# A change to a kernel

A Trainium2 kernel in Tile for eight cores. Each change is traced through the code before it is run; then its result is given, and at the end why.

## The inputs

From the reference program:

~~~python
kernel_name = 'mk_adj_seq_d1_adj_r2_ac45ef'
_drawn_inputs = setup_float32
def setup_float32(seed: int=0):
    np.random.seed(seed)
    _w = jnp.asarray
    def _rec_inputs():
        import jax
        import jax.numpy as jnp
        _gk = jax.random.key(0)
        x = -0.0005207 + 1.001 * jax.random.normal(jax.random.fold_in(_gk, 1), (8, 2048, 128), jnp.float32)
        _w = (1.0 + jnp.arange(2048, dtype=jnp.float32)) ** (-0.5)
        _w = _w / _w.mean()
        _pij = jnp.clip(0.000976562 * _w[:, None] * _w[None, :], 0.0, 1.0)
        _a = jax.random.uniform(jax.random.fold_in(_gk, 2), (8, 2048, 2048)) < _pij
        _a = jnp.logical_or(_a, jnp.eye(2048, dtype=bool))
        _af = _a.astype(jnp.float32)
        _af = _af * jax.random.uniform(jax.random.fold_in(_gk, 3), (8, 2048, 2048), jnp.float32, 0.05, 1)
        adj = _af
        return (x, adj)
    x, adj = _rec_inputs()
    def _L0_gnn_setup():
        import jax, jax.numpy as jnp
        import numpy as np
        ALPHA = 0.2
        key = jax.random.key(0)
        ks = jax.random.split(key, 6)
        B, N, F_IN, F_OUT = (4, 2048, 128, 128)
        return {'input': jax.random.normal(ks[0], (B, N, F_IN), dtype=jnp.float32), 'adj': jax.random.uniform(ks[1], (B, N, N), dtype=jnp.float32), 'W': jax.random.normal(ks[2], (F_IN, F_OUT), dtype=jnp.float32) * (np.sqrt(2.0) / np.sqrt(F_IN)), 'a1': jax.random.normal(ks[3], (F_OUT, 1), dtype=jnp.float32) * 0.1, 'a2': jax.random.normal(ks[4], (F_OUT, 1), dtype=jnp.float32) * 0.1, 'bias': jax.random.normal(ks[5], (N, F_OUT), dtype=jnp.float32) * 0.02}
    _L0_gnn_all = _L0_gnn_setup()
    _L0_gnn_in = {k: v for k, v in _L0_gnn_all.items() if k in ('W', 'a1', 'a2', 'bias')}
    del _L0_gnn_all
    return {'x': x, 'adj': adj, 'L0_gnn_W': _L0_gnn_in['W'], 'L0_gnn_a1': _L0_gnn_in['a1'], 'L0_gnn_a2': _L0_gnn_in['a2'], 'L0_gnn_bias': _L0_gnn_in['bias']}
def setup_float32(seed=0):
    import zlib
    import numpy as np
    out = dict(_drawn_inputs(seed))
    spreads = {}
    factors = {'L0_gnn_a1': 3.197, 'L0_gnn_a2': 2.793, 'L0_gnn_bias': 2.837}
    for name, (base, spread) in spreads.items():
        noise = np.random.default_rng([zlib.crc32(name.encode()), seed]).standard_normal(out[name].shape)
        drawn = base * np.exp(spread * noise) if base else spread * noise
        out[name] = jnp.asarray(drawn.astype(out[name].dtype))
    for name, factor in factors.items():
        out[name] = (out[name] * factor).astype(out[name].dtype)
    return out
def setup_inputs():
    return {k: jnp.asarray(v).astype(jnp.bfloat16) for k, v in setup_float32(0).items()}
~~~

## The kernel

This version passes the check below.

~~~python
from contextlib import ExitStack
from concourse import mybir, bass
from concourse.masks import make_identity
from concourse.replica_groups import get_cc_xor_peer_info
B, N, F = 8, 2048, 128
P = 128
NT = N // P
NC, CW = 4, 512
BF = mybir.dt.bfloat16
FH = mybir.dt.float16
F32 = mybir.dt.float32
ACT = mybir.ActivationFunctionType
ALU = mybir.AluOpType
AX = mybir.AxisListType
ET = mybir.EngineType
KIND = "RRTRTTRTTTTTTTTT"
ADD = "BMPDMPBPPDMMDPPP"
XHAT = "DAADADADDDDDDDDD"
ORDER = ("u0 u1 f0 h0 u2 p0 u4 s0 u3 t1 u6 d3 t3 u5 p1 u10 z0 p2 r0 p3 t6 u7 r1 x0 u8 x1 r2 x2 p4 p5 r3 p6 s6 x3 u14 u11 r4 u9 "
         "x4 r5 p7 d9 z6 p8 x5 u13 r7 r6 x6 p9 r8 x7 x8 p10 u12 p11 r9 d12 x9 p12 u15 p13 r10 r11 x10 r12 x11 p14 r13 x12 x13 p15 r14 x14 z15 r15 x15")
POOL = "m1 a2 m4 a2 a5 a5 m10 a7 a8 a7 m11 a8 a14 a13 a14 a13 a15 a15"
GATE = [-1, -1, -1, 0, 0, 1, 3, 3, 5, 7, 9, 9, 9, 9]
BIAS_AFTER, PRE_AFTER = 1, 10
UBUFS, HALVED = 7, 2
Z_MAX = 1e25
def input_shard_spec():
    return {
        "x": (("core_a", "core_b", "hbm"), None, None),
        "adj": (("core_a", "core_b", "hbm"), None, None),
    }
def safe_y(tc, nc, epool, wpool, spool, adj_v, xT, hj, wsp, f2, ident, wz, y, scratch, base_rows):
    H = N // 2
    f1 = [epool.tile([P, H], F32, name=f"f1f{h}", tag="u") for h in range(2)]
    for c in range(4):
        for h in range(2):
            nc.tensor.matmul(y[c][:], lhsT=wsp[:, 0, h:h + 1].to_broadcast([P, P]), rhs=xT[:, 512 * c:512 * c + 512],
                             start=(h == 0), stop=(h == 1))
        nc.vector.tensor_copy(out=f1[c // 2][:, 512 * (c % 2):512 * (c % 2) + 512], in_=y[c][:])
    for c in range(4):
        base_rows(c, True)
    rows = epool.tile([P, NT, P], BF, name="rows", tag="u")
    e = [epool.tile([P, H], F32, name=f"ef{h}", tag="u") for h in range(2)]
    Pt = wpool.tile([P, N], BF, name="Pf", tag="Pt", bufs=5)
    m = spool.tile([P, 4], F32, name="m")
    z = spool.tile([P, 4], F32, name="zf")
    g = spool.tile([P, 1], F32, name="gf")
    xs = spool.tile([P, F], BF, name="xsf")
    xh = spool.tile([P, F], BF, name="xf", bufs=1)
    with tc.For_i(0, NT, 1) as i:
        nc.scalar.dma_start(out=rows[:], in_=adj_v[:, :, bass.ds(i * P, P)])
        nc.vector.tensor_copy(out=g[:], in_=f2[:, bass.ds(i, 1)])
        nc.vector.tensor_copy(out=xs[:], in_=hj[:, bass.ds(i * F, F)])
        for h in range(2):
            nc.vector.tensor_scalar(out=e[h][:], in0=f1[h][:], scalar1=g[:], scalar2=None, op0=ALU.add)
            nc.vector.scalar_tensor_tensor(out=e[h][:], in0=e[h][:], scalar=0.2, in1=e[h][:], op0=ALU.mult, op1=ALU.max)
            a = scratch[:].bitcast(BF)
            for t in range(8):
                nc.tensor.transpose(a[:, t * P:(t + 1) * P], rows[:, 8 * h + t, :], ident[:])
            nc.vector.tensor_tensor(out=e[h][:], in0=a, in1=e[h][:], op=ALU.mult)
            nc.vector.tensor_reduce(out=m[:, h:h + 1], in_=e[h][:], axis=AX.X, op=ALU.max)
        nc.vector.tensor_tensor(out=m[:, 2:3], in0=m[:, 0:1], in1=m[:, 1:2], op=ALU.max)
        nc.vector.tensor_scalar(out=m[:, 3:4], in0=m[:, 2:3], scalar1=-1.0, scalar2=None, op0=ALU.mult)
        for h in range(2):
            nc.scalar.activation(out=Pt[:, H * h:H * h + H], in_=e[h][:], func=ACT.Exp, bias=m[:, 3:4], accum_out=z[:, h:h + 1])
        nc.vector.tensor_tensor(out=z[:, 2:3], in0=z[:, 0:1], in1=z[:, 1:2], op=ALU.add)
        nc.vector.reciprocal(out=z[:, 3:4], in_=z[:, 2:3])
        nc.vector.tensor_scalar(out=xh[:], in0=xs[:], scalar1=z[:, 3:4], scalar2=None, op0=ALU.mult)
        for c in range(4):
            for k in range(4):
                nc.tensor.matmul(y[c][:, k * P:(k + 1) * P], lhsT=Pt[:, 512 * c + k:512 * c + 512:4], rhs=xh[:],
                                 start=False, stop=False, skip_group_check=True)
    for c in range(4):
        nc.tensor.matmul(y[c][:], lhsT=wz[:, 0:P], rhs=wz[:], start=False, stop=True, skip_group_check=True)
def kernel(tc, ins, outs):
    nc = tc.nc
    x, adj = ins["x"], ins["adj"]
    W, a1, a2, bias = ins["L0_gnn_W"], ins["L0_gnn_a1"], ins["L0_gnn_a2"], ins["L0_gnn_bias"]
    out = outs[0]
    with ExitStack() as stack:
        cpool = stack.enter_context(tc.sbuf_pool(name="const", bufs=1))
        epool = stack.enter_context(tc.sbuf_pool(name="ework", bufs=UBUFS))
        wpool = stack.enter_context(tc.sbuf_pool(name="work", bufs=3))
        spool = stack.enter_context(tc.sbuf_pool(name="small", bufs=4))
        yps = stack.enter_context(tc.psum_pool(name="yps", bufs=1))
        psum = ExitStack()
        aps = psum.enter_context(tc.psum_pool(name="aps", bufs=2))
        xT = cpool.tile([P, N], BF, name="xT")
        hj = cpool.tile([P, NT, F], BF, name="hj")
        Wsb = cpool.tile([P, F], BF, name="Wsb")
        a12 = cpool.tile([P, 2], BF, name="a12")
        bi = cpool.tile([P, NT, F], BF, name="bi")
        adj_v = adj[0].rearrange("(t p) j -> p t j", p=P)
        loads, col = [], {}
        for k in range(NT):
            last = next((l for l in reversed(loads) if l[0] == "R"), None)
            if KIND[k] == "R" and last is not None and len(last[1]) == 1:
                last[1].append(k)
                continue
            loads.append((KIND[k], [k], sum(1 if l[0] == "T" else 2 for l in loads)))
        adj_sb = {}
        for i, (kind, tiles, c0) in enumerate(loads):
            tl = cpool.tile([P, N * len(tiles)], BF, name=f"adj{i}")
            for h, k in enumerate(tiles):
                adj_sb[k], col[k] = tl, c0 + h
        def load(i):
            kind, tiles, c0 = loads[i]
            src = adj[0][:, P * c0:P * (c0 + len(tiles))]
            dst = adj_sb[tiles[0]]
            if kind == "T":
                return nc.sync.dma_start_transpose(out=dst[:], in_=src)
            return nc.sync.dma_start(out=dst[:].rearrange("p (t w) -> p t w", t=NT), in_=src.rearrange("(t p) j -> p t j", p=P))
        nc.sync.dma_start(out=Wsb[:], in_=W[:, :])
        nc.sync.dma_start_transpose(out=xT[:], in_=x[0])
        nc.scalar.dma_start(out=a12[:, 0:1], in_=a1[:, :])
        nc.gpsimd.dma_start(out=a12[:, 1:2], in_=a2[:, :])
        ident = cpool.tile([P, P], BF, name="ident")
        make_identity(nc, ident[:])
        f08 = cpool.tile([P, N], FH, name="f08")
        f02 = cpool.tile([P, N], FH, name="f02")
        f12 = cpool.tile([P, NT, 3], F32, name="f12")
        f2 = f12[:, :, 1]
        f2n = f12[:, :, 2]
        wz = cpool.tile([P, 512], BF, name="wz")
        identh = cpool.tile([P, P], FH, name="identh")
        f1s = cpool.tile([P, NT], F32, name="f1s")
        dg = cpool.tile([P, NT, P], BF, name="dg")
        zr = cpool.tile([P, 2 * NT, 2], F32, name="zr")
        zs = cpool.tile([P, 1], F32, name="zs")
        wact = cpool.tile([P, 1], F32, name="wact")
        wa = cpool.tile([P, 3], F32, name="wa")
        WT = cpool.tile([P, F], BF, name="WT")
        wsp = cpool.tile([P, 3, 2], BF, name="wsp")
        ones = cpool.tile([P, 1], F32, name="ones")
        flg = cpool.tile([1, 1], mybir.dt.int32, name="flg")
        every = cpool.tile([P, B, NT * F], BF, name="every")
        sync_on = lambda d, m: tc.add_manual_dep(
            d.ins, m.ins.name, mybir.DependencyInfo(mybir.DependencyClass.Sync, mybir.DependencyReason.DATA), reason="pace the loads")
        with tc.manual_schedule(engines={ET.PE, ET.DVE, ET.Activation, ET.Pool, ET.SP}):
            for i in range(len(loads)):
                if GATE[i] < 0:
                    load(i)
            nc.vector.memset(wz[:], 0.0)
            nc.vector.tensor_copy(out=identh[:], in_=ident[:])
            nc.scalar.activation(out=wact[:], in_=wz[:, 0:1], func=ACT.Exp)
            warm = aps.tile([P, 512], F32, name="warm", tag="aT")
            def warm_mm(n, w=512):
                for _ in range(n):
                    nc.tensor.matmul(warm[:, 0:w], lhsT=wz[:, 0:P], rhs=wz[:, 0:w], start=True, stop=True)
            warm_mm(4)
            wt_ps = yps.tile([P, F], BF, name="wt_ps", tag="y0")
            nc.tensor.transpose(wt_ps[:], Wsb[:], ident[:])
            warm_mm(2)
            nc.vector.tensor_copy(out=WT[:], in_=wt_ps[:])
            wa_ps = yps.tile([P, 2], F32, name="wa_ps", tag="y1")
            nc.tensor.matmul(wa_ps[:], lhsT=WT[:], rhs=a12[:], start=True, stop=True)
            warm_mm(3)
            nc.vector.tensor_copy(out=wa[:, 0:2], in_=wa_ps[:])
            nc.vector.tensor_scalar(out=wa[:, 2:3], in0=wa_ps[:, 1:2], scalar1=-0.8, scalar2=None, op0=ALU.mult)
            nc.vector.tensor_copy(out=wsp[:, :, 0], in_=wa[:])
            nc.vector.tensor_tensor(out=wsp[:, :, 1], in0=wa[:], in1=wsp[:, :, 0], op=ALU.subtract)
            f2_ps = aps.tile([P, NT, 3, 2], F32, name="f2_ps", tag="aT")
            f1_ps = [yps.tile([P, 512], F32, name=f"f1_{c}", tag=f"y{(c + 2) % 4}") for c in range(4)]
            for c in range(4):
                for h in range(2):
                    nc.tensor.matmul(f1_ps[c][:], lhsT=wsp[:, 0, h:h + 1].to_broadcast([P, P]), rhs=xT[:, 512 * c:512 * c + 512],
                                     start=(h == 0), stop=(h == 1))
                if c == 1:
                    for jt in range(NT):
                        nc.tensor.matmul(f2_ps[:, jt], lhsT=xT[:, P * jt:P * jt + P], rhs=wsp[:], start=True, stop=True)
            def evac(eng, dst, c, scale):
                if eng is nc.vector:
                    eng.tensor_scalar(out=dst[:, 512 * c:512 * c + 512], in0=f1_ps[c][:], scalar1=scale, scalar2=None, op0=ALU.mult)
                else:
                    eng.activation(out=dst[:, 512 * c:512 * c + 512], in_=f1_ps[c][:], func=ACT.Copy, scale=scale)
            evac(nc.vector, f08, 0, 0.8)
            for c in range(1, 4):
                evac(nc.scalar, f08, c, 0.8)
            nc.vector.tensor_reduce(out=f12[:], in_=f2_ps[:], axis=AX.X, op=ALU.add)
            if "B" in ADD:
                nc.gpsimd.tensor_scalar(out=f1s[:], in0=f12[:, :, 0], scalar1=0.2, scalar2=None, op0=ALU.mult)
                for h in range(2):
                    nc.gpsimd.tensor_tensor(out=dg[:, 8 * h:8 * h + 8, :], in0=ident[:].unsqueeze(1).to_broadcast([P, 8, P]),
                                            in1=f1s[:, 8 * h:8 * h + 8].unsqueeze(2).to_broadcast([P, 8, P]), op=ALU.mult)
            nc.gpsimd.memset(ones[:], 1.0)
            us, ss, aTs, Pts, xhs, halves = {}, {}, {}, {}, {}, {}
            def st_u(jt, sl=slice(0, N)):
                c = col[jt]
                if jt not in us:
                    us[jt] = epool.tile([P, N], FH, name="u", tag="u")
                nc.vector.tensor_scalar(out=us[jt][:, sl], in0=f08[:, sl], scalar1=f2n[:, c:c + 1], scalar2=f2[:, c:c + 1],
                                        op0=ALU.max, op1=ALU.add)
            def st_l(jt):
                us[jt] = epool.tile([P, N], FH, name="u", tag="u")
                nc.scalar.activation(out=us[jt][:], in_=f08[:], func=ACT.Prelu, scale=1.25, bias=f12[:, col[jt], 1:2], alpha=0.2)
            def st_a(jt):
                h = halves[jt] = halves.get(jt, -1) + 1
                sl = slice(1024 * h, 1024 * h + 1024)
                nc.gpsimd.tensor_tensor(out=us[jt][:, sl], in0=us[jt][:, sl], in1=f02[:, sl], op=ALU.add)
            def st_d(jt):
                nc.vector.tensor_tensor(out=us[jt][:], in0=us[jt][:], in1=f02[:], op=ALU.add)
            def st_dma(jt):
                nc.gpsimd.dma_start(out=us[jt][:], in_=f02[:], accum_op=ALU.add)
            def block(jt, t):
                _, tiles, c0 = next(l for l in loads if jt in l[1])
                o = P * (len(tiles) * t + col[jt] - c0)
                return adj_sb[jt][:, o:o + P]
            def st_t(jt):
                if KIND[jt] == "T":
                    aTs[jt] = adj_sb[jt][:]
                elif jt not in aTs:
                    aT = aps.tile([P, N], BF, name="aT", tag="aT")
                    for t in range(NT):
                        nc.tensor.transpose(aT[:, t * P:(t + 1) * P], block(jt, t), ident[:])
                    aTs[jt] = aT[:]
            def st_m(jt):
                s = ss[jt] = wpool.tile([P, N], FH, name="s")
                for sl in parts(jt):
                    m = nc.vector.tensor_tensor(out=s[:, sl], in0=aTs[jt][:, sl], in1=us[jt][:, sl], op=ALU.mult)
                for i, after in enumerate(GATE):
                    if after == jt:
                        sync_on(load(i), m)
                if jt == BIAS_AFTER:
                    d = nc.sync.dma_start(out=bi[:].rearrange("p (c k) f -> p c (k f)", c=4),
                                          in_=bias[:, :].rearrange("(c p k) f -> p c (k f)", c=4, k=4))
                    sync_on(d, m)
            def st_e(jt):
                Pt = Pts[jt] = wpool.tile([P, N], BF, name="Pt", tag="Pt", bufs=5)
                for h, sl in enumerate(parts(jt)):
                    nc.scalar.activation(out=Pt[:, sl], in_=ss[jt][:, sl], func=ACT.Exp,
                                         accum_out=zr[:, NT + jt, 0:1] if jt < NT - 1 else zh[:, jt, h:h + 1])
            zh = cpool.tile([P, NT, 2], F32, name="zh")
            def parts(jt):
                return [slice(0, N)] if jt < NT - 1 else [slice(0, N // 2), slice(N // 2, N)]
            def st_s(jt):
                Pt = Pts[jt] = wpool.tile([P, N], BF, name="Pt", tag="Pt", bufs=5)
                for h in range(2):
                    ps = aps.tile([P, 1024], F32, name="sB", tag="aT")
                    for c in range(2):
                        o = 1024 * h + 512 * c
                        nc.tensor.matmul(ps[:, 512 * c:512 * c + 512], lhsT=identh[:], rhs=ss[jt][:, o:o + 512],
                                         start=True, stop=False, skip_group_check=True)
                        for t in range(4):
                            k = 8 * h + 4 * c + t
                            nc.tensor.matmul(ps[:, 512 * c + P * t:512 * c + P * t + P], lhsT=block(jt, k), rhs=dg[:, k, :],
                                             start=False, stop=(t == 3), skip_group_check=True)
                    nc.scalar.activation(out=Pt[:, 1024 * h:1024 * h + 1024], in_=ps[:], func=ACT.Exp, accum_out=zh[:, jt, h:h + 1])
            def st_z(jt):
                nc.vector.tensor_tensor(out=zr[:, NT + jt, 0:1], in0=zh[:, jt, 0:1], in1=zh[:, jt, 1:2], op=ALU.add)
            inv = set()
            def st_r(jt):
                lo = NT + jt - (1 if jt and jt - 1 not in inv else 0)
                nc.vector.reciprocal(out=zr[:, lo:NT + jt + 1, 1], in_=zr[:, lo:NT + jt + 1, 0])
                inv.update((lo - NT, jt))
            def st_x(jt):
                rz = zr[:, NT + jt, 1:2]
                xh = xhs[jt] = spool.tile([P, F], BF, name=f"xh{jt}", bufs=1)
                if XHAT[jt] == "D":
                    nc.vector.tensor_scalar(out=xh[:], in0=hj[:, col[jt], :], scalar1=rz, scalar2=None, op0=ALU.mult)
                else:
                    nc.scalar.activation(out=xh[:], in_=hj[:, col[jt], :], func=ACT.Copy, scale=rz)
            y = []
            def base_rows(c, start):
                nc.tensor.matmul(y[c][:], lhsT=ident[:], rhs=bi[:, 4 * c:4 * c + 4, :], start=start, stop=False, skip_group_check=True)
                for k in range(4):
                    nc.tensor.matmul(y[c][:, k * P:(k + 1) * P], lhsT=xT[:, 512 * c + k:512 * c + 512:4], rhs=ident[:],
                                     start=False, stop=False, skip_group_check=True)
            def st_y(jt):
                for c in range(4):
                    for k in range(4):
                        nc.tensor.matmul(y[c][:, k * P:(k + 1) * P], lhsT=Pts[jt][:, 512 * c + k:512 * c + 512:4], rhs=xhs[jt][:],
                                         start=False, stop=(jt == NT - 1), skip_group_check=True)
            def st_flag():
                for k in range(5):
                    if k == 0:
                        nc.gpsimd.tensor_scalar(out=zr[:, 0:NT, :], in0=f12[:, :, 0:2], scalar1=0.205, scalar2=None, op0=ALU.mult)
                    else:
                        nc.gpsimd.tensor_tensor(out=zr[:, 0:NT, :], in0=zr[:, 0:NT, :], in1=zr[:, 0:NT, :], op=ALU.mult)
            def st_h():
                for c in range(4):
                    h_ps = yps.tile([P, 512], F32, name="h_ps", tag=f"y{(c + 2) % 4}")
                    for k in range(4):
                        o = 512 * c + P * k
                        nc.tensor.matmul(h_ps[:, P * k:P * k + P], lhsT=xT[:, o:o + P], rhs=Wsb[:], start=True, stop=True)
                    nc.scalar.copy(out=hj[:, 4 * c:4 * c + 4, :], in_=h_ps[:])
            if "R" in KIND:
                st_t(KIND.index("R"))
            pool_order = POOL.split()
            cc = None
            toks = ORDER.split()
            have_f02 = False
            first = [int(t[1:]) for t in toks[:HALVED]]
            for sl in (slice(0, N // 2), slice(N // 2, N)):
                for k in first:
                    st_u(k, sl)
            for tok in toks[HALVED:]:
                op, k = tok[0], int(tok[1:])
                if op == "z" and k == NT - 1:
                    break
                if op == "u":
                    st_u(k)
                elif op == "s":
                    st_s(k)
                elif op == "d":
                    st_d(k)
                elif op == "t":
                    st_t(k)
                elif op == "p":
                    st_t(k)
                    st_m(k)
                    if ADD[k] != "B":
                        st_e(k)
                elif op == "l":
                    st_l(k)
                elif op == "f":
                    nc.scalar.activation(out=f02[:], in_=f08[:], func=ACT.Copy, scale=0.25)
                    have_f02 = True
                elif op == "g":
                    nc.vector.tensor_scalar(out=f02[:], in0=f08[:], scalar1=0.25, scalar2=None, op0=ALU.mult)
                    have_f02 = True
                elif op == "h":
                    st_h()
                elif op == "z":
                    st_z(k)
                elif op == "r":
                    st_r(k)
                else:
                    if k == 0:
                        y += [yps.tile([P, 512], F32, name=f"y{c}", tag=f"y{c}") for c in range(4)]
                        for c in range(4):
                            nc.tensor.matmul(y[c][:], lhsT=wz[:, 0:P], rhs=wz[:], start=True, stop=False, skip_group_check=True)
                    st_x(k)
                    st_y(k)
                if tok == f"p{PRE_AFTER}":
                    for c in range(4):
                        base_rows(c, False)
                while have_f02 and pool_order and int(pool_order[0][1:]) in us:
                    pt = pool_order.pop(0)
                    (st_a if pt[0] == "a" else st_dma)(int(pt[1:]))
                if cc is None and not pool_order and tok == "p15":
                    st_flag()
                    cc = stack.enter_context(tc.collective(replica_groups=[list(range(8))], shared_outs=[every[:]], sems=14))
            if True:
                def take_y(c):
                    dst = every[:, 0, 512 * c:512 * c + 512]
                    if c % 2 == 0:
                        nc.scalar.copy(out=dst, in_=y[c][:])
                    else:
                        nc.vector.tensor_copy(out=dst, in_=y[c][:])
                nc.vector.tensor_reduce(out=zs[:], in_=zr[:, 0:2 * NT - 1, :].rearrange("p t a -> p (t a)"), axis=AX.X, op=ALU.add)
                scratch = aps.tile([P, 512], F32, name="scratch", tag="aT")
                fl = scratch[0:1, 0:1]
                nc.tensor.matmul(fl, lhsT=ones[:], rhs=zs[:], start=True, stop=False)
                st_z(NT - 1)
                st_r(NT - 1)
                st_x(NT - 1)
                for h in range(2):
                    nc.tensor.matmul(fl, lhsT=ones[:], rhs=zr[:, 2 * NT - 1, h:h + 1], start=False, stop=(h == 1))
                nc.vector.tensor_scalar(out=flg[:], in0=fl, scalar1=Z_MAX, scalar2=None, op0=ALU.is_le)
                st_y(NT - 1)
                take_y(0)
                take_y(1)
                safe = nc.values_load(flg[0:1, 0:1], engines=[ET.PE, ET.DVE, ET.Activation, ET.SP, ET.Pool], min_val=0, max_val=1)
                with tc.If(safe < 1):
                    safe_y(tc, nc, epool, wpool, spool, adj_v, xT, hj[:].rearrange("p t f -> p (t f)"), wsp, f2, ident, wz, y, scratch,
                           base_rows)
                    take_y(0)
                    take_y(1)
                take_y(2)
                take_y(3)
            psum.close()
        out_v = out.rearrange("b (c p k) f -> p c b (k f)", c=4, k=4)
        pieces = [((1,), 0, 2), ((1,), 2, 4)] + [((r, r + 1), c, c + 1) for r, c in (
            (4, 0), (2, 0), (4, 1), (4, 2), (6, 0), (2, 1), (4, 3), (2, 2), (6, 1), (2, 3), (6, 2), (6, 3))]
        for arm in tc.SwitchCoreId([ET.Pool, ET.SP], n=128):
            rank = arm.logical % 8
            info = {r: get_cc_xor_peer_info(arm.logical - rank + r, r) for r in range(1, 8)}
            if rank:
                to = info[rank]
                for c in range(NC):
                    sl = slice(CW * c, CW * c + CW)
                    sem = next(cc.sems[i] for i, (who, lo, hi) in enumerate(pieces) if rank in who and lo <= c < hi)
                    cc.remote_dma(every[:, rank, sl], every[:, 0, sl], remote_sem=sem,
                                  pid=to.peer_pid, routing_id=to.peer_routing_id, dma_engine_mask=to.peer_dma_mask)
            else:
                cc.wait_entry_barrier(synchronizes=[])
                def write(who, lo, hi):
                    if hi - lo == 1:
                        nc.sync.dma_start(out=out_v[:, lo, who[0]:who[-1] + 1, :],
                                          in_=every[:, who[0]:who[-1] + 1, CW * lo:CW * hi])
                    else:
                        nc.sync.dma_start(out=out_v[:, lo:hi, who[0], :],
                                          in_=every[:, who[0], CW * lo:CW * hi].rearrange("p (c w) -> p c w", c=hi - lo))
                write((0,), 0, 1)
                write((0,), 1, 2)
                write((0,), 2, 3)
                for i, (who, lo, hi) in enumerate(pieces):
                    n = (hi - lo) * sum(bin(info[r].peer_dma_mask).count("1") for r in who)
                    cc.wait_inc(cc.sems[i], n, acquire=[every[:, who[0]:who[-1] + 1, CW * lo:CW * hi]])
                    write(who, lo, hi)
                    if i == 0:
                        write((0,), 3, 4)
~~~

## The check

Each version is built for the chip and then run in the instruction-level simulator with its race detector on. The run must end, and the outputs must be finite and agree with the reference within bounds. A version can fail by a data race, a semaphore race, a deadlock, NaN or inf, wrong values, a read of memory that it has not written, or a refusal by the build. The simulator fills memory that was never written with NaN and refuses most reads of bytes that still belong to an earlier tile. Tile gives a tile its slot at its first write; tiles of one tag take their slots in the order in which the code first writes them, while other ready work may be reordered; a deadlock over slots is found when the kernel is built.

## Change 1, to the kernel above

~~~diff
--- before.py
+++ after.py
@@ -3,7 +3,7 @@
 from concourse.masks import make_identity
 from concourse.replica_groups import get_cc_xor_peer_info
 B, N, F = 8, 2048, 128
-P = 128
+P, HP = 128, 64
 NT = N // P
 NC, CW = 4, 512
 BF = mybir.dt.bfloat16
@@ -21,7 +21,7 @@
 POOL = "m1 a2 m4 a2 a5 a5 m10 a7 a8 a7 m11 a8 a14 a13 a14 a13 a15 a15"
 GATE = [-1, -1, -1, 0, 0, 1, 3, 3, 5, 7, 9, 9, 9, 9]
 BIAS_AFTER, PRE_AFTER = 1, 10
-UBUFS, HALVED = 7, 2
+UBUFS, HALVED = 7, 3
 Z_MAX = 1e25
 def input_shard_spec():
     return {
@@ -123,7 +123,8 @@
         wz = cpool.tile([P, 512], BF, name="wz")
         identh = cpool.tile([P, P], FH, name="identh")
         f1s = cpool.tile([P, NT], F32, name="f1s")
-        dg = cpool.tile([P, NT, P], BF, name="dg")
+        dg = cpool.tile([P, NT, HP], BF, name="dg")
+        idh = cpool.tile([P, HP], BF, name="idh")
         zr = cpool.tile([P, 2 * NT, 2], F32, name="zr")
         zs = cpool.tile([P, 1], F32, name="zs")
         wact = cpool.tile([P, 1], F32, name="wact")
@@ -141,6 +142,7 @@
                     load(i)
             nc.vector.memset(wz[:], 0.0)
             nc.vector.tensor_copy(out=identh[:], in_=ident[:])
+            nc.vector.tensor_tensor(out=idh[:], in0=ident[:, 0:HP], in1=ident[:, HP:P], op=ALU.add)
             nc.scalar.activation(out=wact[:], in_=wz[:, 0:1], func=ACT.Exp)
             warm = aps.tile([P, 512], F32, name="warm", tag="aT")
             def warm_mm(n, w=512):
@@ -179,8 +181,8 @@
             if "B" in ADD:
                 nc.gpsimd.tensor_scalar(out=f1s[:], in0=f12[:, :, 0], scalar1=0.2, scalar2=None, op0=ALU.mult)
                 for h in range(2):
-                    nc.gpsimd.tensor_tensor(out=dg[:, 8 * h:8 * h + 8, :], in0=ident[:].unsqueeze(1).to_broadcast([P, 8, P]),
-                                            in1=f1s[:, 8 * h:8 * h + 8].unsqueeze(2).to_broadcast([P, 8, P]), op=ALU.mult)
+                    nc.gpsimd.tensor_tensor(out=dg[:, 8 * h:8 * h + 8, :], in0=idh[:].unsqueeze(1).to_broadcast([P, 8, HP]),
+                                            in1=f1s[:, 8 * h:8 * h + 8].unsqueeze(2).to_broadcast([P, 8, HP]), op=ALU.mult)
             nc.gpsimd.memset(ones[:], 1.0)
             us, ss, aTs, Pts, xhs, halves = {}, {}, {}, {}, {}, {}
             def st_u(jt, sl=slice(0, N)):
@@ -241,8 +243,10 @@
                                          start=True, stop=False, skip_group_check=True)
                         for t in range(4):
                             k = 8 * h + 4 * c + t
-                            nc.tensor.matmul(ps[:, 512 * c + P * t:512 * c + P * t + P], lhsT=block(jt, k), rhs=dg[:, k, :],
-                                             start=False, stop=(t == 3), skip_group_check=True)
+                            for q in range(0, P, HP):
+                                o = 512 * c + P * t + q
+                                nc.tensor.matmul(ps[:, o:o + HP], lhsT=block(jt, k)[q:q + HP, :], rhs=dg[q:q + HP, k, :],
+                                                 start=False, stop=(t == 3 and q > 0), skip_group_check=True)
                     nc.scalar.activation(out=Pt[:, 1024 * h:1024 * h + 1024], in_=ps[:], func=ACT.Exp, accum_out=zh[:, jt, h:h + 1])
             def st_z(jt):
                 nc.vector.tensor_tensor(out=zr[:, NT + jt, 0:1], in0=zh[:, jt, 0:1], in1=zh[:, jt, 1:2], op=ALU.add)
@@ -288,11 +292,11 @@
             cc = None
             toks = ORDER.split()
             have_f02 = False
-            first = [int(t[1:]) for t in toks[:HALVED]]
+            first = [int(t[1:]) for t in toks if t[0] == "u"][:HALVED]
             for sl in (slice(0, N // 2), slice(N // 2, N)):
                 for k in first:
                     st_u(k, sl)
-            for tok in toks[HALVED:]:
+            for tok in [t for t in toks if t not in [f"u{k}" for k in first]]:
                 op, k = tok[0], int(tok[1:])
                 if op == "z" and k == NT - 1:
                     break
~~~

### Trace

1. The diff, hunk by hunk.
 - `P, HP = 128, 64` adds a constant.
 - `HALVED = 3` (was 2) makes three u tiles be written in halves; tag "u", 7 slots.
 - `dg` shrinks from [128, 16, 128] to [128, 16, 64] BF; a new const tile `idh` [128, 64] BF appears.
 - A DVE add of the two column halves of `ident` writes `idh`.
 - The two Pool multiplies that build `dg` take `idh` and width 64.
 - `st_s`: each K=128, N=128 matmul becomes two K=64, N=64 matmuls on partitions 0–63 and 64–127, into columns of the same `ps` (tag "aT", 2 banks per tile).
 - `first` and the token loop now select u tokens by name rather than by position.

2. Tokens. ORDER begins `u0 u1 f0 h0 u2 p0 u4`. The u tokens start u0, u1, u2, so `first` = [0, 1, 2]. The new loop drops exactly "u0", "u1" and "u2" and keeps every other token in order, beginning with f0. The DVE queue gets u0a u1a u2a u0b u1b u2b. First writes under tag "u" are still in the order 0, 1, 2, 4, 3, 6, so the first three take three of seven slots with no wait.

3. Could moving u2 ahead of f0 and h0 close a cycle? `st_u` reads `f08`, `f2n` and `f2`. These are written by the evacuations and the `tensor_reduce`, all issued earlier. f0 runs on ACT and reads `f08`; h0 runs on PE and ACT. No u2 operand comes from them, so there is no cycle.

4. Pool order. The list is popped only once `have_f02` is true. At f0, m1 is popped as before, and a2 now follows at once because 2 is in `us`; formerly it waited for token u2. m4 still waits for u4. The first a2 takes half 0 through `halves.get(jt, -1) + 1`, and the second takes half 1 after m4, as before. The order m1, a2, m4, a2 is unchanged, and `us[2]` has both halves written earlier in program order. Closed.

5. Who writes `idh`? The DVE add reads `ident`, filled by `make_identity` beforehand; both inputs start at partition 0, so there is no quadrant mismatch. idh[p, m] = 1 exactly where p mod 64 = m, as ident[p, m] and ident[p, m+64] are never both 1. Values 0 and 1 are exact in BF. The Pool multiply reads [P, 8, 64] broadcasts of `idh` and `f1s` and writes dg[:, 0:8, :] and then dg[:, 8:16, :]. Shapes agree, everything is in SBUF, and the reads come after the write in program order, for which Tile adds the wait. Space falls: `dg` loses 2 KiB per partition and `idh` adds 128 bytes.

6. Is the algebra of the split right? For q = 0, out[i, m] = Σ_p block[p, i] · dg[p, k, m] over p in 0–63, giving block[m, i] · f1s[m, k] in column m. For q = 64, p runs over 64–127 and m picks p = 64 + m, giving block[64+m, i] · f1s[64+m, k] in column 64 + m. This equals the old diagonal product, column by column. "B" occurs at ADD[0] and ADD[6], and KIND[0] and KIND[6] are both R, so `block` yields untransposed blocks.

7. Does reusing the name `o` corrupt an index? The outer `o = 1024 * h + 512 * c` is read by the `identh` matmul before the inner loop overwrites it, and is recomputed for the next c. For h=0, c=0: t=0 gives o = 0 and 64; t=3 gives 384 and 448, ending at 512. For c=1: t=0 gives 512 and 576; t=3 gives 896 and 960, ending at 1024. Each 64-column output stays within one 2 KiB bank. `block` has its own local `o`. Closed.

8. Accumulation flags. The `identh` matmul with `start=True` covers all 512 columns of the bank and 128 partitions; it clears the bits, then sets them all. The sixteen-wide column pieces become eight 64-wide pieces per bank, all `start=False`, so each adds to the `identh` product. `stop` is true only at t=3, q=64. The sum is right if the writes land one at a time.

9. Operand positions. `block(jt, k)[q:q + HP, :]` and `dg[q:q + HP, k, :]` both start at partition 0 or 64, legal row starts. The output starts at PSUM partition 0 with M = 128, so every matmul writes all four quadrants.

10. Do the writes in fact land one at a time? q=0 uses array rows 0–63, and q=64 uses rows 64–127. These are two row tiles of one tiling mode. The Trainium skill's TensorE page says that matmuls on distinct row groups run concurrently, about 4 ns apart in start, and that LDWEIGHTS is pulled ahead when the row groups differ. Both conditions hold between `q = 0` and `q = 64`.

11. Which bank do they write? For h=0, c=0, t=0 the pair writes ps[:, 0:64] and ps[:, 64:128]: bytes 0–255 and 256–511 of one 2 KiB bank, on partitions 0–127. The next, t=1, q=0, follows the rows-64 matmul and writes ps[:, 128:192], the same bank again. The last pair of c=1 writes 896:960 and 960:1024, both in the second bank. So all eight pieces of each bank alternate between row tiles in one bank × quadrant. Disjoint columns do not help: the Trainium skill's PSUM page states that different row tiles may not access the same bank at the same time, that software must synchronise them, and that a pair of this kind raises a collision at 4 or more fp32 columns per matmul. Here there are 64.

12. Does anything order the pair? Between the two matmuls there is only the inner `for q in range(0, P, HP)`; there is no read, no DVE or ACT access and no other tile. Both write the same tile `ps` from TensorE. Tile gives two TensorE instructions queue order only, and its guarantee excludes precisely different row tiles in one bank. In-order start and completion of matmuls does not separate two streams 4 ns apart. `manual_schedule` fixes issue order and likewise inserts no completion wait. The old code used all 128 rows per matmul, so every pair shared row groups and could not overlap. The `identh` matmul still spans all rows, so it conflicts with neither half. The suspicion stands, and follows to an unordered pair of PSUM writes.

13. Remaining places. The ACT Exp reads `ps` after both banks' final matmuls, a tracked dependency on the tile. `safe_y` reads neither `dg` nor `idh`, and its transposes and matmuls span 128 rows. The `aT` slots keep their first-write order, since the `sB` tiles are still first written by the `identh` matmul. The collective and output code is untouched.

14. Weighing. The scheduling change, the new tile and the algebra all close. One fault remains: in `st_s`, first met at token s0, the two halves write one bank × quadrant from row tiles 0–63 and 64–127 with nothing between them. It recurs at every t for tiles 0 and 6. Values would be right if the writes were serial, so the expected report is a PSUM bank conflict between TensorE writes rather than a wrong sum. The remaining doubt is whether the detector models row tiles of the array. The forecast is a race in PSUM.

Verdict before the run: it fails with a data race (chance of passing: 14 in 100).

### Result

The version failed with a data race.

~~~text
concourse.bass_interp.WorkerRaceCondition: Worker process crashed during simulation: 1 (exit code 1), 2 (exit code 1), 3 (exit code 1), 4 (exit code 1), 5 (exit code 1), 6 (exit code 1), 7 (exit code 1), 8 (exit code 1)
Worker 1 raised bass_rust.PsumBankConflict: PSUM bank conflict (core 0): PE WRITE(sB_286) and the earlier PE WRITE(sB_286) both use PSUM bank 6, partitions 0-31, and nothing orders them: the earlier instruction is PE instruction #138 and engine PE is only synchronized with PE instructions through #102. PSUM collision: two Tensor Engine matmuls from different row tiles (stationary operands at SBUF partitions 0 and 64, tiling mode 64x128) write the same PSUM bank quadrant (partitions 0-127 and 0-127) without ordering. The PE array runs different row tiles of one tiling mode concurrently; on trn2 [cut]
Prior Instruction I-288 :  PE Matmult wait:S[Pool_88]>=4 out=[dt.float32@sB_286_set:[[1024, 128], [1, 64]]] in=[dt.bfloat16@dg_146_set:[[1024, 64], [1, 64]], dt.bfloat16@adj0_117_set:[[4096, 64], [1, 128]]] start_tensor_calc=False stop_tensor_calc=False tile_size=(64, 128) tile_position=(0, 0) ldweights=False  layer=timed_kernel
Current Instruction I-289 :  PE Matmult out=[dt.float32@sB_286_set+64:[[1024, 128], [1, 64]]] in=[dt.bfloat16@dg_146_set+65536:[[1024, 64], [1, 64]], dt.bfloat16@adj0_117_set+262144:[[4096, 64], [1, 128]]] start_tensor_calc=False stop_tensor_calc=False tile_size=(64, 128) tile_position=(64, 0) ldweights=False  layer=timed_kernel
Prior Instruction Traceback:
File "kernel.py", line 306, in kernel
st_s(k)
File "kernel.py", line 248, in st_s
nc.tensor.matmul(ps[:, o:o + HP], lhsT=block(jt, k)[q:q + HP, :], rhs=dg[q:q + HP, k, :],
~~~

## Trying a fix

Steps 10 to 12 found this. The message names I-288 and I-289, tile positions (0, 0) and (64, 0), both writing `sB_286` in bank 6 unordered. A repair must give each row tile its own bank; permuting columns inside `ps` keeps the half-width `dg`.

~~~diff
--- before.py
+++ after.py
@@ -238,15 +238,17 @@
                 for h in range(2):
                     ps = aps.tile([P, 1024], F32, name="sB", tag="aT")
-                    for c in range(2):
-                        o = 1024 * h + 512 * c
-                        nc.tensor.matmul(ps[:, 512 * c:512 * c + 512], lhsT=identh[:], rhs=ss[jt][:, o:o + 512],
+                    sv = ss[jt][:, 1024 * h:1024 * h + 1024].rearrange("p (t q w) -> p q t w", t=8, q=2)
+                    pv = Pt[:, 1024 * h:1024 * h + 1024].rearrange("p (t q w) -> p q t w", t=8, q=2)
+                    for b in range(2):
+                        nc.tensor.matmul(ps[:, 512 * b:512 * b + 512], lhsT=identh[:], rhs=sv[:, b],
                                          start=True, stop=False, skip_group_check=True)
-                        for t in range(4):
-                            k = 8 * h + 4 * c + t
-                            for q in range(0, P, HP):
-                                o = 512 * c + P * t + q
-                                nc.tensor.matmul(ps[:, o:o + HP], lhsT=block(jt, k)[q:q + HP, :], rhs=dg[q:q + HP, k, :],
-                                                 start=False, stop=(t == 3 and q > 0), skip_group_check=True)
-                    nc.scalar.activation(out=Pt[:, 1024 * h:1024 * h + 1024], in_=ps[:], func=ACT.Exp, accum_out=zh[:, jt, h:h + 1])
+                    for t in range(8):
+                        k = 8 * h + t
+                        for b in range(2):
+                            q, o = HP * b, 512 * b + HP * t
+                            nc.tensor.matmul(ps[:, o:o + HP], lhsT=block(jt, k)[q:q + HP, :], rhs=dg[q:q + HP, k, :],
+                                             start=False, stop=(t == 7), skip_group_check=True)
+                    nc.scalar.activation(out=pv, in_=ps[:].rearrange("p (q t w) -> p q t w", q=2, t=8), func=ACT.Exp,
+                                         accum_out=zh[:, jt, h:h + 1])
             def st_z(jt):
                 nc.vector.tensor_tensor(out=zr[:, NT + jt, 0:1], in0=zh[:, jt, 0:1], in1=zh[:, jt, 1:2], op=ALU.add)
~~~

Rows 0 to 63 now write only the first bank of `ps`, rows 64 to 127 only the second. Eight 64-column pieces fill each 512-column bank, and the Exp restores the order in `Pt` with the same sum. No space is added. The main risk is a refusal of three free dimensions together with `accum_out`; a smaller one is the strided moving operand. Both look likely to be accepted. Chance of passing: 85 in 100.

The patched version passed the check.

In the code each half-row stream writes its own bank. The run bears out that this removes the conflict, that the Exp restores column order, and that the build accepts the rearranged operands. It cures the fault without a wait; the patched version was not run on a chip. "must give each row tile its own bank" is too strong: a completion wait would also order the writes. "write only the first bank" omits the `identh` matmuls, which span all rows and write both banks. The ordered layout of `ps` is given up.

## Why change 1 failed

The rule is in the Trainium skill's "PSUM — Partial Sum Buffer": different row tiles of one tiling mode run concurrently, so two TensorE writes from them may not meet in one bank and quadrant unordered; distinct columns do not help. Before the change, `lhsT=block(jt, k)` spanned all 128 rows, so no second row tile existed. A chip would meet the fault too: the same page measured error 1004 at 4 or more fp32 columns per matmul.

The trace in hindsight. Steps 10 to 12 decided it, and the message settles the doubt in step 14 whether "the detector models row tiles".

Step 8 is false in "sixteen-wide column pieces become eight 64-wide pieces per bank": `for t in range(4)` gave four 128-wide pieces per bank, which became eight 64-wide ones. The verdict does not depend on it.

Step 12's "`manual_schedule` fixes issue order and likewise inserts no completion wait" rested on builder behaviour that is not printed; the message's "nothing orders them" supports it for this pair.

To carry over. To carry over-rule: When a matmul is split along its contraction rows into pieces at different SBUF start partitions, check that no two pieces from different row tiles of one tiling mode write one PSUM bank and quadrant with nothing ordering them, even at disjoint columns; TensorE queue order does not order different row tiles of one tiling mode.
